# A change to a kernel

A Trainium2 kernel in raw Bass. Each change is traced through the code before it is run; then its result is given, and at the end why.

## The inputs

From the reference program:

~~~python
kernel_name = 'mk_xattn_seq_d1_seqx_r4_d6b856'
~~~

The reference program's inputs, by name, type and shape:

~~~text
x: float32 [16, 256, 320]
ctx_2048: float32 [16, 256, 512]
fside_Bx4x4_0: float32 [16, 4, 4]
L0_xattn_w_q: float32 [320, 320]
L0_xattn_w_k: float32 [512, 320]
L0_xattn_w_v: float32 [512, 320]
L0_xattn_w_k_ip: float32 [512, 320]
L0_xattn_w_v_ip: float32 [512, 320]
L0_xattn_w_out: float32 [320, 320]
L0_xattn_b_out: float32 [320]
~~~

## The kernel

This version passes the check below. Parts that the changes do not touch are left out, as marked.

~~~python
import numpy as np
import concourse.bass as bass
from concourse import mybir
from contextlib import ExitStack
B, S, D, C = 16, 256, 320, 512
H, DH = 20, 16
NIP = 4
KEYS = 256
TEXT = KEYS - 2 * NIP
NSP = KEYS - TEXT
GRID = 16
NEG = -10000.0
PAIRS = H // 2
GB = 2
GROUPS = B // GB
GT = GB * S
QUADS = H // 4
OC = -(-H // 8)
SCALE = DH ** -0.5
P = 128
XC, CC = 3, C // P
OT = S // P
MT_ROWS = [128, 128, 64]
TAIL = MT_ROWS[2]
VW = 2 * D
HEAD = 64
MASKS = 1 + NIP
KINDS = 4
MAX_AT = (7, 15)
# ... lines 30 to 36 stand in the diff
    ALU = mybir.AluOpType
    ACT = mybir.ActivationFunctionType
    AX = mybir.AxisListType
    q_parts = nc.dram_tensor("q_parts", [2, D, B * S], f32, kind="Internal").ap()
    k_parts = nc.dram_tensor("k_parts", [2, D, B * KEYS], f32, kind="Internal").ap()
    v_rows = nc.dram_tensor("v_rows", [B, 2, P, D], f32, kind="Internal").ap()
    v_sp_rows = nc.dram_tensor("v_sp_rows", [B, NSP, D], f32, kind="Internal").ap()
    aux_rows = nc.dram_tensor("aux_rows", [B, 2 * DH, S], f32, kind="Internal").ap()
    max_rows = nc.dram_tensor("max_rows", [2, 32, S], f32, kind="Internal").ap()
    kaux_rows = nc.dram_tensor("kaux_rows", [2 * DH, KEYS], f32, kind="Internal").ap()
    ctx = ExitStack()
    with ctx:
        def sb(name, shape, dt=f32):
            return ctx.enter_context(nc.sbuf_tensor(name, shape, dt))
        def sem(name):
            return ctx.enter_context(nc.semaphore(name))
# ... lines 53 to 55 left out
        o_all = sb("o_all", [P, 2 * SLOTS * S + 3 * OC * S])
        o_turned = sb("o_turned", [P, SLOTS * 2 * S])
        inv_cols = sb("inv_cols", [P, SLOTS, 2 * S // 32])
        v_cur = sb("v_cur", [P, 2, 3, VW])
        x_all = sb("x_all", [P, 6 * S])
        out_sb = sb("out_sb", [P, OT, D])
        wo_sb = sb("wo_sb", [P, OC, D])
        bias_sb = sb("bias_sb", [P, D])
        max_cols = sb("max_cols", [P, 2, 2, 32], f32r)
        row_buf = sb("row_buf", [P, 2, 2 * 32])
        x_hi = sb("x_hi", [P, XC, GT], f32r)
        x_lo = sb("x_lo", [P, 2, GT], f32r)
        wq_hl = sb("wq_hl", [P, XC, 2 * D], f32r)
# ... lines 69 to 80 stand in the diff
        raw = sb("raw", [P, XC * GT])
        sp_ctx_hl = stack2[:, 0:2 * CC * P].rearrange("p (s c n) -> p s c n", s=2, c=CC)
        q_stacks = [q_stack[:, 0, :], q_stack[:, 1, :], stack2[:, 0:PAIRS * S]]
        k_stacks = [k_stack[:, 0, :], k_stack[:, 1, :], stack2[:, PAIRS * S:PAIRS * (S + KEYS)]]
        flat_q = q_stack[:, :, :].rearrange("p a n -> p (a n)")
        wkip_hl = flat_q[:, 0:2 * CC * D].rearrange("p (s c n) -> p s c n", s=2, c=CC)
        wvip_hl = flat_q[:, 2 * CC * D:4 * CC * D].rearrange("p (s c n) -> p s c n", s=2, c=CC)
        o_raw = o_all[:, 0:2 * SLOTS * S].rearrange("p (k n) -> p k n", k=SLOTS)
        at = 2 * SLOTS * S
# ... lines 90 to 96 stand in the diff
            return cols.rearrange("p (c n) -> p c n", c=XC)
        flat_p = probs[:, :, :].rearrange("p a n -> p (a n)")
        wkip_raw, wvip_raw, wk_raw = (
            flat_p[:, i * CC * D:(i + 1) * CC * D].rearrange("p (c n) -> p c n", c=CC) for i in range(3))
        vsp_out = flat_p[:, 2 * CC * D:2 * CC * D + D]
# ... lines 102 to 111 stand in the diff
        score_t = bank("score_t", 2)
        score_q = bank("score_q", 4)
        pv = bank("pv", 1)
# ... lines 115 to 125 left out
        def out_bank(b, t):
            return score_t[:, 0:D] if b == B - 1 and t else pj[:, 0:D]
        def score_pair(b, p):
# ... lines 129 to 136 stand in the diff
        ld = {n: sem("loaded_" + n) for n in ("sp", "wkip", "wvip", "wq", "wk", "wv", "small", "boxes")}
        w_high = sem("w_high")
        w_low = sem("w_low")
        x_loaded, c_loaded = sem("x_loaded"), [sem("c_loaded0"), sem("c_loaded1")]
        x_high, c_high = sem("x_high"), sem("c_high")
        x_split, c_split = sem("x_split"), sem("c_split")
        x_tail = sem("x_tail")
        tile_ready = sem("tile_ready")
        hi_done, lo_done = sem("hi_done"), sem("lo_done")
        tail_step = sem("tail_step")
        v_evac = sem("v_evac")
# ... lines 148 to 154 stand in the diff
        covered_ready = sem("covered_ready")
        kaux_stored, kaux_loaded = sem("kaux_stored"), sem("kaux_loaded")
        aux_stored = sem("aux_stored")
        stack_loaded = [sem(f"stack_loaded{w}") for w in range(3)]
        v_loaded, v_spread = sem("v_loaded"), sem("v_spread")
        vsp_loaded = [sem("vsp_loaded0"), sem("vsp_loaded1")]
# ... lines 161 to 167 stand in the diff
        turned, inv_done, scaled = sem("turned"), sem("inv_done"), sem("scaled")
        biased = sem("biased")
        o_added = sem("o_added")
        o_ready = sem("o_ready")
        out_ready, out_done, out_stored = sem("out_ready"), sem("out_done"), sem("out_stored")
        def wide(w, s):
# ... lines 174 to 179 stand in the diff
        def values_of(par, kind, h):
            return v_cur[:, par, kind, 2 * DH * h:2 * DH * (h + 1)]
# ... lines 182 to 184 left out
        def q_cols(w, p, e, a, n):
            return q_stacks[w][HEAD * e:HEAD * e + HEAD, p * S + a:p * S + a + n]
        def k_cols(w, p, e, a, n):
            return k_stacks[w][HEAD * e:HEAD * e + HEAD, p * KEYS + a:p * KEYS + a + n]
        def rows_of(stack, kind):
            return stack[kind::KINDS, :].rearrange("p (a n) -> p a n", a=PAIRS).bitcast(f32)
        def turned_blocks(n):
            k = n % SLOTS
            return o_turned[:, k * 2 * S:(k + 1) * 2 * S].rearrange("p (j n) -> p j n", n=32)
        slot = lambda u, p: (PAIRS * u + p) % 4
        def there(b):
# ... lines 196 to 206 stand in the diff
                eng.wait_ge(v_evac, 4 * g + j - 2)
            else:
                eng.wait_ge(lo_done, 6 * g + (j if j < 3 else j - 4) + 1)
        block = ctx.enter_context(nc.Block())
        @block.sync
        def _(sp):
            def rows(a):
                return a.rearrange("(c p) n -> p c n", p=P)
            def load_wq():
                sp.dma_start(wq_raw[:, 0:2, :], rows(wq[0:256, :])).then_inc(ld["wq"], 16)
# ... lines 217 to 223 stand in the diff
                    sp.wait_ge(c_split, 2 * g)
                else:
                    sp.wait_ge(c_split, 2 * g + 1)
                sp.dma_start(c_raw(g, h), rows(ctxT[h * 256:h * 256 + 256, g * GT:(g + 1) * GT]))\
                    .then_inc(c_loaded[h], 16)
            def load_x(g):
                need(sp, x_tail, g)
                if g >= 2:
                    sp.wait_ge(c_split, 2 * g + 2)
                cols = slice(g * GT, (g + 1) * GT)
                sp.dma_start(x_raw(g)[:, 0:2, :], rows(xT[0:256, cols])).then_inc(x_loaded, 16)
                for at in (0, 64):
                    sp.dma_start(x_raw(g)[at:at + 64, 2, :], xT[256:320, cols]).then_inc(x_loaded, 16)
            def store_tile(n):
                g, j = n // TILES, n % TILES
                if 3 <= j < 7:
                    t = j - 3
                    sp.wait_ge(v_evac, 4 * g + t + 1)
                    dst = v_rows.rearrange("b k p n -> (b k) p n")[2 * GB * g + t]
                    sp.dma_start(dst, v_out[:, t % 2, :]).then_inc(v_stored[t % 2], 16)
                else:
# ... lines 245 to 281 stand in the diff
            def load_q(b, j):
                src = q_parts[j // 2, :, b * S:(b + 1) * S].rearrange("(a er) n -> er a n", a=PAIRS)
                sp.dma_start(rows_of(q_stacks[b % 3], j), src).then_inc(stack_loaded[b % 3], 16)
            def load_aux(b):
                sp.dma_start(rows_of(q_stacks[b % 3], KINDS - 1),
                             aux_rows[b].unsqueeze(1).broadcast_to([2 * DH, PAIRS, S])).then_inc(stack_loaded[b % 3], 16)
            def load_k(b, j):
                src = k_parts[j % 2, :, b * KEYS:(b + 1) * KEYS].rearrange("(a er) n -> er a n", a=PAIRS)
                sp.dma_start(rows_of(k_stacks[b % 3], j), src).then_inc(stack_loaded[b % 3], 16)
            def load_stack_k(b):
                for r in range(3):
                    sp.wait_ge(qk_stored[r], 32 * (2 * (b // GB) + 1))
                for j in range(3):
                    load_k(b, j)
            def load_stack_q(b):
                for r in range(3):
                    sp.wait_ge(qk_stored[r], 32 * (2 * (b // GB) + 2))
                for j in range(3):
                    load_q(b, j)
                load_aux(b)
            def load_values(b):
                for r in range(2):
                    sp.wait_ge(v_stored[r], 32 * (b // GB + 1))
                need(sp, v_spread, 2 * b)
                sp.dma_start(v_stage[:, :, :], v_rows[b].rearrange("k p n -> p k n")).then_inc(v_loaded, 16)
                sp.dma_start(slots(b % 2, 2)[0][P - NSP:P], v_sp_rows[b].rearrange("p (h n) -> p h n", h=H))\
                    .then_inc(vsp_loaded[b % 2], 16)
            def load_residual(b):
                sp.dma_start(x_res[:, b % 2, :, :], rows(x[b * S:(b + 1) * S, :])).then_inc(xr_loaded[b % 2], 16)
            def store_out(b):
                sp.wait_ge(out_done, OT * (b + 1))
                sp.dma_start(rows(out[b * S:(b + 1) * S, :]), out_sb[:, :, :]).then_inc(out_stored, 16)
# ... lines 314 to 339 stand in the diff
                if host and t % 2 and g + 1 < GROUPS:
                    load_c(g + 1, 0)
                if ahead:
                    need(sp, st_ready, PAIRS * t)
                    load_stack_k(t + 2)
                if next_:
                    need(sp, pv_ready, QUADS * t)
                    load_values(t + 1)
                if there(t - 2):
# ... lines 349 to 354 stand in the diff
                    load_stack_q(t + 2)
                if next_:
                    store_rows(t + 1, 0)
                if host:
                    store_tile(5 * (t + 4) + 1)
                if next_:
                    load_rows(t + 1, 0)
                if host and t % 2 and g + 1 < GROUPS:
                    load_c(g + 1, 1)
                if host:
                    store_tile(5 * (t + 4) + 2)
# ... lines 366 to 372 stand in the diff
                sp.wait_ge(out_done, OT * (B - 1) + t + 1)
                at = (B - 1) * S + t * P
                sp.dma_start(out[at:at + P, :], out_sb[:, t, :]).then_inc(out_stored, 16)
            sp.wait_ge(out_stored, 16 * (B - 1 + OT))
        @block.gpsimd
        def _(pool):
            pool.dma_start(boxes[:, :], bbox).then_inc(ld["boxes"], 16)
            pool.dma_start(grid_sb, grid).then_inc(ld["boxes"], 16)
            pool.dma_start(kaux_rows, kaux).then_inc(kaux_stored, 16)
            pool.dma_start(text_mask[:, :], vones).then_inc(ld["boxes"], 16)
            pool.memset(v_cur[:, :, 2, :], 0.0).then_inc(preset, 1)
            pool.memset(max_cols[:, :, :, :].bitcast(f32), 0.0).then_inc(preset, 1)
            pool.memset(zeros[:, :], 0.0).then_inc(preset, 1)
            pool.memset(o_norm_t[:, :, :, :], 0.0).then_inc(preset, 1)
            pool.wait_ge(ld["boxes"], 48)
            pool.wait_ge(preset, 4)
            aux_of = aux_rows.rearrange("b (e r) n -> b e r n", e=2)
            for e in range(2):
                pool.dma_start(aux_of[:, e, MASKS:DH, :], zeros[:, :].unsqueeze(1).broadcast_to(
                    [B, DH - MASKS, S])).then_inc(aux_stored, 16)
            pool.wait_ge(mask_done, 1)
# ... lines 394 to 400 stand in the diff
                for kind in (1, 2):
                    pool.tensor_scalar(slots(par, kind)[1], slots(par, 0)[1], text_mask[:, kind - 1:kind], None,
                                       ALU.mult).then_inc(preset, 1)
            pool.wait_ge(ld["wvip"], 16)
            pool.wait_ge(kaux_stored, 16)
# ... lines 406 to 417 stand in the diff
                pool.wait_ge(v_loaded, 16 * (b + 1))
                need(pool, pv_ready, QUADS * (b - 1))
# ... lines 420 to 422 left out
            def normalise(b):
                u = b % 2
                pool.wait_ge(xr_loaded[u], 8 * (b - u) + 16)
                pool.tensor_tensor(x_res[:, u, :, :], x_res[:, u, :, :],
                                   bias_sb[:, :].unsqueeze(1).broadcast_to([P, OT, D]), ALU.add).then_inc(biased, 1)
                for k in range(QUADS):
# ... lines 429 to 433 left out
                    pool.tensor_tensor(out, out, inv_cols[:, n % SLOTS, :].unsqueeze(2).broadcast_to(
                        [P, 2 * S // 32, DH]), ALU.mult).then_inc(scaled, 1)
                    pool.wait_ge(scaled, n + 1)
                    need(pool, o_ready, OC * (b - 1) + k // 2 + 1)
                    half = (k % 2) * DH
                    pool.tensor_tensor(o_norm_t[:, k // 2, :, half:half + DH], out[:, 0:S // 32, :],
                                       out[:, S // 32:, :], ALU.add).then_inc(o_added, 1)
            spread_values(0)
            pool.wait_ge(ld["small"], 32)
# ... lines 443 to 445 left out
        def _(act):
            def high(dst, src, loaded, value):
                act.wait_ge(loaded, value)
# ... lines 449 to 455 stand in the diff
                act.wait_ge(x_loaded, 48 * (g + 1))
                need(act, tile_ready, TILES * g)
# ... lines 458 to 464 stand in the diff
                    out, src = v_out[:, t % 2, :], tile_bank(n)[:, 0:D]
                    if t % 2:
                        nc.scalar.activation(out, src, ACT.Copy, scale=text_mask[:, 0:1]).then_inc(v_evac, 1)
                    else:
                        nc.scalar.activation(out, src, ACT.Copy).then_inc(v_evac, 1)
# ... lines 470 to 477 stand in the diff
                nc.scalar.activation(narrow(w, 0), raw[:, :, 2 * P:D], ACT.Copy).then_inc(w_high, 1)
            high_parts(wk_hl, wk_raw, ld["wk"], 16)
            for h in range(2):
# ... lines 481 to 510 stand in the diff
                need(act, turned, n + 1 - SLOTS)
                nc.scalar.activation(o_raw[:, n % SLOTS, :], pv[:, :], ACT.Copy).then_inc(o_evac, 1)
            def batch(t):
                g = (t + 4) // 2
                for p in range(PAIRS):
                    if there(t):
                        act.wait_ge(st_ready, PAIRS * t + p + 1)
                        if p % 2 == 0:
# ... lines 519 to 525 stand in the diff
                        if there(t + off):
# ... lines 527 to 532 stand in the diff
            act.wait_ge(sp_stored, 16)
            for t in range(B + 1):
                batch(t)
        @block.vector
        def _(dve):
# ... lines 538 to 542 left out
            def box_masks():
                dve.wait_ge(ld["boxes"], 48)
# ... lines 545 to 556 left out
            def low(dst, raw, hi):
                n_low[0] += 1
                dve.wait_ge(w_high, n_low[0])
                nc.vector.tensor_tensor(dst, raw, hi.bitcast(f32), ALU.subtract).then_inc(w_low, 1)
# ... lines 561 to 565 left out
            def split_x(g):
                dve.wait_ge(x_high, g + 1)
                nc.vector.tensor_tensor(x_lo[:, :, :], x_raw(g)[:, 0:2, :], x_hi[:, 0:2, :].bitcast(f32),
                                        ALU.subtract).then_inc(x_split, 1)
                nc.vector.tensor_tensor(x_hi[64:128, 2, :], x_raw(g)[64:128, 2, :],
                                        x_hi[64:128, 2, :].bitcast(f32), ALU.subtract).then_inc(x_tail, 1)
            def tile(n):
                g, j = n // TILES, n % TILES
                if 3 <= j < 7:
                    return
# ... lines 576 to 582 stand in the diff
                    dve.wait_ge(tail_step, 2 * g + j // 3 + 1)
                    nc.vector.tensor_tensor(low_part, tile_bank(n)[0:r, :], tail_rest[:, :], ALU.add)\
                        .then_inc(lo_done, 1)
# ... lines 586 to 591 stand in the diff
                    need(dve, rows_turned, 2 * b + h - 1)
                dve.wait_ge(sq_ready, PAIRS * b + p + 1)
                both = score_pair(b, p)
                nc.vector.tensor_reduce(out=max_cols[:, h, :, at:at + 4:2].rearrange("p t e -> p e t"),
                                        in_=both[:, :, :, 0:TEXT], op=ALU.max, axis=AX.X, negate=True)
                nc.vector.tensor_reduce(out=max_cols[:, h, :, at + 1:at + 4:2].rearrange("p t e -> p e t"),
                                        in_=both[:, :, :, TEXT:KEYS], op=ALU.max, axis=AX.X, negate=True)\
# ... lines 599 to 605 stand in the diff
                n_low[0] += 1
                dve.wait_ge(w_high, n_low[0])
                nc.vector.tensor_tensor(wide(w, 1), raw[:, :, 0:2 * P], wide(w, 0).bitcast(f32), ALU.subtract)
                nc.vector.tensor_tensor(narrow(w, 1), raw[:, :, 2 * P:D], narrow(w, 0).bitcast(f32), ALU.subtract)\
                    .then_inc(w_low, 1)
            low_parts(wk_hl, wk_raw)
            for h in range(2):
                split_c(0, h)
            box_masks()
# ... lines 615 to 639 stand in the diff
                dve.wait_ge(o_evac, n + 1)
                need(dve, o_added, n + 1 - SLOTS)
# ... lines 642 to 644 left out
                nc.vector.reciprocal(inv_cols[:, n % SLOTS, :], turned_blocks(n)[:, :, DH]).then_inc(inv_done, 1)
            def turn_back(b, c):
                dve.wait_ge(o_added, QUADS * b + min(2 * c + 2, QUADS))
                if c == 0:
                    need(dve, out_ready, OT * (b - 1))
                nc.vector.transpose(o_norm[:, b % 2, c, :].rearrange("p (j n) -> p j n", n=32),
                                    o_norm_t[:, c, :, :]).then_inc(o_ready, 1)
            def finish(b, t):
                dve.wait_ge(out_ready, OT * b + t + 1)
                if t == 0:
                    need(dve, out_stored, 16 * b)
# ... lines 656 to 658 left out
            def batch(t):
                g = (t + 4) // 2
                for p in range(PAIRS):
                    if there(t + 1):
# ... lines 663 to 669 stand in the diff
                        if there(t + off):
                            turn_back(t + off, c)
# ... lines 672 to 677 left out
                    if hosted(t) and t % 2 and g + 1 < GROUPS and p in SPLIT_C_LO:
                        split_c(g + 1, SPLIT_C_LO[p])
                    if hosted(t) and t % 2 == 0 and p == SPLIT_X_LO:
# ... lines 681 to 685 left out
        def _(pe):
# ... lines 687 to 691 left out
            def wide_tile(out, w, m, c, x_hi_, x_lo_, start, stop):
                cols = slice(m * P, m * P + P)
# ... lines 694 to 706 left out
            def k_tile(g, m, out):
# ... lines 708 to 712 left out
                last.then_inc(tile_ready, 1)
            def v_tile(g, t, out):
# ... lines 715 to 718 left out
                last.then_inc(tile_ready, 1)
            def q_tile(g, m, out):
                for c in range(XC):
                    x_, ends = (x_hi[:, c, :], x_lo[:, c, :] if c < 2 else None), (c == 0, c == XC - 1)
                    last = wide_tile(out, wq_hl, m, c, *x_, *ends) if m < 2 else narrow_tile(out, wq_hl, c, *x_, *ends)
                last.then_inc(tile_ready, 1)
            def query_scores(b, p):
                n = PAIRS * b + p
# ... lines 727 to 730 left out
                if p == 0 or not double(b):
                    need(pe, max_done, n)
# ... lines 733 to 739 stand in the diff
                        tile_freed(pe, TILES * GROUPS - back)
                for tile in range(2):
                    for e in range(2):
                        last = mm(score_bank(b, p, e)[:, tile * KEYS:(tile + 1) * KEYS],
                                  q_cols(b % 3, p, e, tile * P, P), k_cols(b % 3, p, e, 0, KEYS), start=True, stop=True)
                last.then_inc(sq_ready, 1)
# ... lines 746 to 759 stand in the diff
                elif j < 7:
# ... lines 761 to 768 stand in the diff
                    for c in range(CC):
                        last = three(ksp_out[m][0:r, :], wkip_hl[:, 0, c, m * P:m * P + r],
# ... lines 771 to 776 stand in the diff
                                 wvip_hl[:, 0, c, :], wvip_hl[:, 1, c, :], c == 0, c == CC - 1)
                last.then_inc(vsp_ready, 1)
# ... lines 779 to 788 stand in the diff
            pe.wait_ge(mask_done, 1)
            def key_scores(b, p):
                if b == 0 and p == 0:
                    pe.wait_ge(max_done, PAIRS)
                if p % HALF == 0:
                    pe.wait_ge(rows_loaded[p // HALF], 16 * (b + 1))
                if b < B - 1 or p == 0:
                    need(pe, exp_done, PAIRS * b + p)
                elif p == 1:
                    pe.wait_ge(max_done, PAIRS * B)
                else:
                    pe.wait_ge(exp_done, PAIRS * b + p - 1)
# ... lines 801 to 806 left out
            def values(b, k):
# ... lines 808 to 812 left out
                pe.wait_ge(exp_done, PAIRS * b + 2 * (k + 1))
                for kind in range(3):
                    tile = min(kind, 1)
                    for t in range(4):
                        a = (t % 2) * 2 * S + tile * S
                        at = S if kind == 2 else 0
# ... lines 819 to 822 left out
            def project_out(b, t, c):
                if t == 0:
                    pe.wait_ge(o_ready, OC * b + c + 1)
                if c == 0:
                    need(pe, out_done, OT * b + (t if b < B - 1 else 0))
                last = mm(out_bank(b, t), o_norm[:, b % 2, c, t * P:t * P + P], wo_sb[:, c, :],
                          start=c == 0, stop=c == OC - 1)
# ... lines 830 to 838 stand in the diff
                    if there(t):
                        key_scores(t, p)
# ... lines 841 to 843 left out
                        if there(t + off):
                            values(t + off, k)
# ... lines 846 to 853 stand in the diff
VALUES[0] = [(QUADS - 1, -1)]
EVACUATE = {2: [(0, 0)], 4: [(1, 0)], 6: [(2, 0)], 8: [(3, 0)], 0: [(4, -1)]}
# ... lines 856 to 862 left out
_INS = ["x", "xT", "ctxT", "ctx_sp", "bbox", "wq", "wk", "wv", "wk_ip", "wv_ip", "wo", "bias",
# ... lines 864 to 909 left out
~~~

## The check

Each version is built for the chip and then run in the instruction-level simulator with its race detector on. The run must end, and the outputs must be finite and agree with the reference within bounds. A version can fail by a data race, a semaphore race, a deadlock, NaN or inf, wrong values, a read of memory that it has not written, or a refusal by the build. The simulator fills memory that was never written with NaN and refuses most reads of bytes that still belong to an earlier tile.

## Change 1, to the kernel above

~~~diff
--- before.py
+++ after.py
@@ -30,7 +30,8 @@
 HALF = PAIRS // 2
 SLOTS = 3
 TILES = 10
-LONE = 15
+LONE = 12
+FIRST = [0, 1, 2, 7, 8, 9, 3, 4, 5, 6]
 LAST_HOST = B - 5
 def xattn(nc, x, xT, ctxT, ctx_sp, bbox, wq, wk, wv, wk_ip, wv_ip, wo, bias, grid, kaux, vones, out):
     f32, f32r = mybir.dt.float32, mybir.dt.float32r
@@ -69,12 +70,11 @@
         wk_hl = sb("wk_hl", [P, CC, 2 * D], f32r)
         wv_hl = sb("wv_hl", [P, 2, CC, D], f32r)
         qk_out = sb("qk_out", [P, 3, 2, GT], f32r)
-        tail_rest = sb("tail_rest", [MT_ROWS[2], GT])
         v_out = sb("v_out", [P, 2, D])
         v_stage = sb("v_stage", [P, 2, D])
         text_mask = sb("text_mask", [P, 2 + B])
         boxes = sb("boxes", [B * NIP, 4])
-        zeros = sb("zeros", [B, S])
+        ksp_parts = sb("ksp_parts", [P, 2, XC, P], f32r)
         stack2 = sb("stack2", [P, PAIRS * (S + KEYS)], f32r)
         c_hi = sb("c_hi", [P, CC, GT], f32r)
         c_lo = sb("c_lo", [P, CC, GT], f32r)
@@ -90,7 +90,7 @@
         o_norm = o_all[:, at:at + 2 * OC * S].rearrange("p (u c n) -> p u c n", u=2, c=OC)
         o_norm_t = o_all[:, at + 2 * OC * S:at + 3 * OC * S].rearrange("p (c j n) -> p c j n", c=OC, n=32)
         def c_raw(g, h):
-            cols = o_all[:, at:at + 2 * GT] if g < 2 and h == 1 else raw[:, 0:2 * GT]
+            cols = o_all[:, at:at + 2 * GT] if g < 3 and h == 1 else raw[:, 0:2 * GT]
             return cols.rearrange("p (c n) -> p c n", c=2)
         def x_raw(g):
             cols = o_all[:, 0:XC * GT] if g < 2 else raw[:, :]
@@ -102,10 +102,13 @@
         wq_raw, wv_raw = (v_cur[:, i, 0:2, :].rearrange("p k n -> p (k n)")[:, 0:n * D].rearrange(
             "p (c n) -> p c n", c=n) for i, n in ((0, XC), (1, CC)))
         sp_raw = o_turned[:, 2 * XC * P:2 * XC * P + CC * P].rearrange("p (c n) -> p c n", c=CC)
-        ksp_parts = o_turned[:, 0:2 * XC * P].bitcast(f32r).rearrange("p (s m n) -> p s m n", s=2, m=XC)
+        tail_rest = qk_out[TAIL:P, 2, 0, :].bitcast(f32)
+        first_q = [flat_p[:, at:at + 2 * GT].bitcast(f32r).rearrange("p (s n) -> p s n", s=2)
+                   for at in (2 * CC * D + 2 * D - 128, 0, CC * D)]
         x_res = x_all[:, 0:2 * OT * D].rearrange("p (u t n) -> p u t n", u=2, t=OT)
         parts = x_all[0:B * NIP, :].rearrange("p (k n) -> p k n", k=6)
         grid_sb, inside, box_mask, dummy_mask = parts[:, 0:2, :], parts[:, 2, :], parts[:, 3, :], parts[0:B, 4, :]
+        zeros = parts[0:B, 5, :]
         box_sum = text_mask[0:B * NIP, 2:2 + B]
         def bank(name, n):
             return ctx.enter_context(nc.psum_tensor(name, [P, n * 512], f32))
@@ -129,8 +132,16 @@
             return score_both(b, p).rearrange("p (e t n) -> p e t n", e=2, t=2)
         lone_banks = [pj[:, :], pv[:, :], score_t[:, 0:512], score_t[:, 512:1024], score_q[:, 1536:2048]]
         host_banks = [score_q[:, 1024:1536], score_q[:, 1536:2048]]
+        def place(n):
+            return FIRST.index(n) if n < TILES else n
+        def bank_of(n):
+            return place(n) % 5 if n < LONE else 5 - n % 2
         def tile_bank(n):
-            return lone_banks[n % 5] if n < LONE else host_banks[n % 2]
+            return lone_banks[place(n) % 5] if n < LONE else host_banks[n % 2]
+        def bank_before(n):
+            order = FIRST + list(range(TILES, TILES * GROUPS))
+            earlier = [m for m in order[:place(n)] if bank_of(m) == bank_of(n)]
+            return earlier[-1] if earlier else None
         ksp_out = [score_q[:, 0:P], score_q[:, 512:512 + P], score_q[:, 0:P]]
         vsp_psum = score_q[:, 1024:1024 + D]
         covered = score_q[0:B, 512 + P:512 + P + S]
@@ -148,7 +159,7 @@
         qk_stored = [sem(f"qk_stored{r}") for r in range(3)]
         v_stored = [sem("v_stored0"), sem("v_stored1")]
         ksp_ready, ksp_hi, ksp_lo = sem("ksp_ready"), sem("ksp_hi"), sem("ksp_lo")
-        ksp_stored = sem("ksp_stored")
+        k_filled = sem("k_filled")
         vsp_ready, vsp_done = sem("vsp_ready"), sem("vsp_done")
         sp_stored = sem("sp_stored")
         preset, mask_step, mask_done = sem("preset"), sem("mask_step"), sem("mask_done")
@@ -161,7 +172,7 @@
         xr_loaded = [sem("xr_loaded0"), sem("xr_loaded1")]
         sq_ready, max_done = sem("sq_ready"), sem("max_done")
         rows_turned = sem("rows_turned")
-        rows_stored = sem("rows_stored")
+        rows_stored, first_stored = sem("rows_stored"), sem("first_stored")
         rows_loaded = [sem("rows_loaded0"), sem("rows_loaded1")]
         st_ready, exp_done = sem("st_ready"), sem("exp_done")
         pv_ready, o_evac = sem("pv_ready"), sem("o_evac")
@@ -174,6 +185,8 @@
             return w[:, :, 2 * P * s:2 * P * s + 2 * P]
         def narrow(w, s):
             return w[:, :, 4 * P + TAIL * s:4 * P + TAIL * s + TAIL]
+        def qk_slot(g, j):
+            return first_q[j - 3] if g == 0 and j >= 3 else qk_out[:, j % 3, :, :]
         def need(eng, s, value):
             if not isinstance(value, int) or value > 0:
                 eng.wait_ge(s, value)
@@ -196,11 +209,14 @@
             return 0 <= b < B
         def hosted(t):
             return -1 <= t <= LAST_HOST
+        def tile_made(t, p):
+            if t == -1:
+                return LONE + p - 1 if 1 <= p <= 15 - LONE + 5 else None
+            return 5 * (t + 4) + p // 2 if hosted(t) and p % 2 else None
         def tile_due(t, p):
-            if p % 2:
-                return None
-            n = 5 * (t + 4) + p // 2 - 1
-            return n if (hosted(t) if p else hosted(t - 1)) else None
+            if t == -1 and p == 0:
+                return LONE - 1
+            return tile_made(t, p - 1) if p else tile_made(t - 1, PAIRS - 1)
         def tile_freed(eng, n):
             g, j = n // TILES, n % TILES
             if 3 <= j < 7:
@@ -217,7 +233,7 @@
                 for at in (0, 64):
                     sp.dma_start(wq_raw[at:at + 64, 2, :], wq[256:320, :]).then_inc(ld["wq"], 16)
             def load_c(g, h):
-                if g < 2:
+                if g < 3:
                     need(sp, c_split, 2 * g + h - 1)
                 elif h == 0:
                     need(sp, x_tail, g if g > 2 else 0)
@@ -245,37 +261,36 @@
                     store_qk(g, j if j < 3 else j - 4)
             def store_qk(g, j):
                 m, r, ring = j % 3, MT_ROWS[j % 3], j % 3
-                src = qk_out[0:r, ring, :, :].bitcast(f32)
-                sp.wait_ge(lo_done, 6 * g + j + 1)
+                src = qk_slot(g, j)[0:r].bitcast(f32)
+                if j >= 3:
+                    sp.wait_ge(lo_done, 6 * g + j + 1)
+                else:
+                    sp.wait_ge(k_filled, 3 * g + j + 1)
+                parts = q_parts if j >= 3 else k_parts
                 for s in range(2):
-                    if j >= 3:
-                        sp.dma_start(q_parts[s, m * P:m * P + r, g * GT:(g + 1) * GT], src[:, s, :])\
-                            .then_inc(qk_stored[ring], 16)
-                    else:
-                        dst = k_parts[s].rearrange("p (b n) -> p b n", n=KEYS)[
-                            m * P:m * P + r, g * GB:(g + 1) * GB, 0:TEXT]
-                        sp.dma_start(dst, src[:, s].rearrange("p (b n) -> p b n", b=GB)[:, :, 0:TEXT])\
-                            .then_inc(qk_stored[ring], 16)
+                    sp.dma_start(parts[s, m * P:m * P + r, g * GT:(g + 1) * GT], src[:, s, :])\
+                        .then_inc(qk_stored[ring], 16)
             def store_rows(b, h):
                 sp.wait_ge(rows_turned, 2 * b + h + 1)
                 sp.dma_start(max_rows[h].rearrange("r (t i n) -> i r t n", t=2, i=4),
                              row_buf[:, h, :].rearrange("p (t n) -> p t n", t=2)).then_inc(rows_stored, 16)
             def load_rows(b, h):
-                sp.wait_ge(rows_stored, 16 * (2 * b + h + 1))
+                sp.wait_ge(rows_stored, 16 * (2 * b + h))
                 dst = q_stacks[b % 3][2 * DH - 1::2 * DH, h * HALF * S:(h + 1) * HALF * S]
                 sp.dma_start(dst.rearrange("p (a n) -> p a n", a=HALF).bitcast(f32),
                              max_rows[h][0:4 * HALF, :].rearrange("(a x) n -> x a n", x=4)).then_inc(rows_loaded[h], 16)
             sp.dma_start(wk_raw, rows(wk)).then_inc(ld["wk"], 16)
             for h in range(2):
                 load_c(0, h)
-            sp.dma_start(wv_raw, rows(wv)).then_inc(ld["wv"], 16)
             load_x(0)
-            sp.dma_start(wq_raw[:, 0:2, :], rows(wq[0:256, :])).then_inc(ld["wq"], 16)
-            for at in (0, 64):
-                sp.dma_start(wq_raw[at:at + 64, 2, :], wq[256:320, :]).then_inc(ld["wq"], 16)
+            load_wq()
             sp.dma_start(sp_raw, rows(ctx_sp)).then_inc(ld["sp"], 16)
             sp.dma_start(wkip_raw, rows(wk_ip)).then_inc(ld["wkip"], 16)
+            sp.dma_start(wv_raw, rows(wv)).then_inc(ld["wv"], 16)
             sp.dma_start(wvip_raw, rows(wv_ip)).then_inc(ld["wvip"], 16)
+            for h in range(2):
+                load_c(1, h)
+            load_x(1)
             def load_small():
                 sp.dma_start(wo_sb[:, :, :], rows(wo)).then_inc(ld["small"], 16)
                 sp.dma_start(bias_sb[:, :], bias.broadcast_to([P, D])).then_inc(ld["small"], 16)
@@ -314,26 +329,31 @@
             def lone(first, last):
                 for n in range(first, last):
                     store_tile(n)
-            lone(0, 5)
-            for h in range(2):
-                load_c(1, h)
-            lone(5, 7)
-            load_x(1)
+            lone(0, 3)
             lone(7, 10)
-            sp.wait_ge(ksp_stored, 96)
             load_stack_k(0)
+            store_tile(3)
             sp.wait_ge(aux_stored, 96)
             load_stack_q(0)
-            lone(10, 12)
+            lone(4, 7)
+            for h in range(2):
+                load_c(2, h)
+            lone(10, LONE - 1)
             sp.wait_ge(sp_stored, 16)
-            load_small()
-            lone(12, 14)
+            def first_batch():
+                load_stack_k(1)
+                load_stack_q(1)
+                store_tile(LONE - 1)
+                load_values(0)
+                for n in range(LONE, 19):
+                    store_tile(n)
+                store_rows(0, 1)
             def batch(t):
                 host, next_, ahead = hosted(t), there(t + 1), there(t + 2)
                 g = (t + 4) // 2
                 if t >= 0:
                     load_rows(t, 1)
-                if hosted(t - 1) or t == -1:
+                if hosted(t - 1):
                     store_tile(5 * (t + 4) - 1)
                 if host and t % 2 == 0:
                     load_x(g)
@@ -349,6 +369,8 @@
                     store_out(t - 2)
                 if t >= 0:
                     load_residual(t)
+                if t == 0:
+                    load_small()
                 if host:
                     store_tile(5 * (t + 4))
                 if ahead:
@@ -366,7 +388,8 @@
                     store_tile(5 * (t + 4) + 3)
                 if next_:
                     store_rows(t + 1, 1)
-            for t in range(-1, B):
+            first_batch()
+            for t in range(B):
                 batch(t)
             store_out(B - 2)
             for t in range(OT):
@@ -394,7 +417,7 @@
             for e in range(2):
                 pool.dma_start(aux_of[:, e, 1:MASKS, :], box_mask).then_inc(aux_stored, 16)
                 pool.dma_start(aux_of[:, e, 0, :], dummy_mask).then_inc(aux_stored, 16)
-            pool.wait_ge(w_low, 3)
+            pool.wait_ge(w_low, 5)
             for par in range(2):
                 pool.memset(slots(par, 0)[1], 1.0).then_inc(preset, 1)
                 pool.wait_ge(preset, 5 + 3 * par)
@@ -406,12 +429,6 @@
             for w in range(3):
                 pool.dma_start(rows_of(k_stacks[w], KINDS - 1),
                                kaux_rows.unsqueeze(1).broadcast_to([2 * DH, PAIRS, KEYS])).then_inc(kaux_loaded, 16)
-            for m, r in enumerate(MT_ROWS):
-                pool.wait_ge(ksp_lo, m + 1)
-                for s in range(2):
-                    pool.dma_start(k_parts[s, m * P:m * P + r, :].rearrange("p (b n) -> p b n", b=B)[:, :, TEXT:KEYS],
-                                   ksp_parts[0:r, s, m, :].rearrange("p (b n) -> p b n", b=B).bitcast(f32))\
-                        .then_inc(ksp_stored, 16)
             pool.wait_ge(vsp_done, 1)
             pool.dma_start(v_sp_rows.rearrange("b p n -> (b p) n"), vsp_out[:, :]).then_inc(sp_stored, 16)
             def spread_values(b):
@@ -449,7 +466,7 @@
                 nc.scalar.activation(dst, src, ACT.Copy).then_inc(w_high, 1)
             def split_c(g, h):
                 if h == 0:
-                    need(act, tile_ready, TILES * (g - 1) + 7)
+                    need(act, tile_ready, TILES if g == 1 else TILES * (g - 1) + 7 if g else 0)
                 act.wait_ge(c_loaded[h], 16 * (g + 1))
                 nc.scalar.activation(c_hi[:, 2 * h:2 * h + 2, :], c_raw(g, h), ACT.Copy).then_inc(c_high, 1)
             def split_x(g):
@@ -458,7 +475,7 @@
                 nc.scalar.activation(x_hi[:, :, :], x_raw(g), ACT.Copy).then_inc(x_high, 1)
             def tile(n):
                 g, j = n // TILES, n % TILES
-                act.wait_ge(tile_ready, n + 1)
+                act.wait_ge(tile_ready, place(n) + 1)
                 if 3 <= j < 7:
                     t = j - 3
                     need(act, v_stored[t % 2], 16 * (2 * g + t // 2))
@@ -470,8 +487,11 @@
                 else:
                     j = j if j < 3 else j - 4
                     r = MT_ROWS[j % 3]
-                    need(act, qk_stored[j % 3], 32 * (2 * g + j // 3))
-                    nc.scalar.activation(qk_out[0:r, j % 3, 0, :], tile_bank(n)[0:r, :], ACT.Copy).then_inc(hi_done, 1)
+                    if g == 0 and j >= 3:
+                        act.wait_ge(w_low, [1, 4, 6][j - 3])
+                    else:
+                        need(act, qk_stored[j % 3], 32 * (2 * g + j // 3))
+                    nc.scalar.activation(qk_slot(g, j)[0:r, 0, :], tile_bank(n)[0:r, :], ACT.Copy).then_inc(hi_done, 1)
             def high_parts(w, raw, loaded, value):
                 act.wait_ge(loaded, value)
                 nc.scalar.activation(wide(w, 0), raw[:, :, 0:2 * P], ACT.Copy)
@@ -481,30 +501,36 @@
                 split_c(0, h)
             tile(0)
             split_x(0)
-            high(wv_hl[:, 0], wv_raw, ld["wv"], 16)
             high_parts(wq_hl, wq_raw, ld["wq"], 48)
+            high(sp_ctx_hl[:, 0], sp_raw, ld["sp"], 16)
+            high(wkip_hl[:, 0], wkip_raw, ld["wkip"], 16)
             tile(1)
             tile(2)
-            high(sp_ctx_hl[:, 0], sp_raw, ld["sp"], 16)
-            high(wkip_hl[:, 0], wkip_raw, ld["wkip"], 16)
-            high(wvip_hl[:, 0], wvip_raw, ld["wvip"], 16)
-            for n in range(3, 5):
-                tile(n)
+            high(wv_hl[:, 0], wv_raw, ld["wv"], 16)
             for m, r in enumerate(MT_ROWS):
                 act.wait_ge(ksp_ready, m + 1)
                 nc.scalar.activation(ksp_parts[0:r, 0, m, :], ksp_out[m][0:r, :], ACT.Copy).then_inc(ksp_hi, 1)
-            act.wait_ge(vsp_ready, 1)
-            nc.scalar.activation(vsp_out, vsp_psum, ACT.Copy).then_inc(vsp_done, 1)
-            for n in range(5, 7):
+            high(wvip_hl[:, 0], wvip_raw, ld["wvip"], 16)
+            for n in range(7, 10):
+                tile(n)
+            split_x(1)
+            for n in range(3, 7):
                 tile(n)
             for h in range(2):
                 split_c(1, h)
-            for n in range(7, 10):
+            act.wait_ge(vsp_ready, 1)
+            nc.scalar.activation(vsp_out, vsp_psum, ACT.Copy).then_inc(vsp_done, 1)
+            for n in range(TILES, LONE - 1):
                 tile(n)
-            tile(10)
-            split_x(1)
-            for n in range(11, 14):
-                tile(n)
+            def store_first_rows():
+                act.wait_ge(rows_turned, 1)
+                act.dma_start(max_rows[0].rearrange("r (t i n) -> i r t n", t=2, i=4),
+                              row_buf[:, 0, :].rearrange("p (t n) -> p t n", t=2)).then_inc(first_stored, 16)
+            def load_first_rows():
+                act.wait_ge(first_stored, 16)
+                dst = q_stacks[0][2 * DH - 1::2 * DH, 0:HALF * S]
+                act.dma_start(dst.rearrange("p (a n) -> p a n", a=HALF).bitcast(f32),
+                              max_rows[0][0:4 * HALF, :].rearrange("(a x) n -> x a n", x=4)).then_inc(rows_loaded[0], 16)
             def evacuate(b, k):
                 n = QUADS * b + k
                 act.wait_ge(pv_ready, n + 1)
@@ -519,7 +545,7 @@
                             need(act, pv_ready, QUADS * t + (p - 4) // 2 + 1)
                         nc.scalar.activation(probs[:, slot(t % 2, p), :], key_bank(t, p), ACT.Exp, scale=SCALE)\
                             .then_inc(exp_done, 1)
-                    n = tile_due(t, p) if t >= 0 or p else LONE - 1
+                    n = tile_due(t, p)
                     if n is not None:
                         tile(n)
                     for k, off in EVACUATE.get(p, ()):
@@ -527,6 +553,10 @@
                             evacuate(t + off, k)
                     if hosted(t) and t % 2 and g + 1 < GROUPS and p in SPLIT_C_HI:
                         split_c(g + 1, SPLIT_C_HI[p])
+                    if t == -1 and p == 6:
+                        store_first_rows()
+                    if t == -1 and p == 9:
+                        load_first_rows()
                     if hosted(t) and t % 2 == 0 and p == SPLIT_X_HI:
                         split_x(g)
             batch(-1)
@@ -576,7 +606,7 @@
                 j = j if j < 3 else j - 4
                 r = MT_ROWS[j % 3]
                 dve.wait_ge(hi_done, 6 * g + j + 1)
-                high_part, low_part = qk_out[0:r, j % 3, 0, :].bitcast(f32), qk_out[0:r, j % 3, 1, :]
+                high_part, low_part = qk_slot(g, j)[0:r, 0, :].bitcast(f32), qk_slot(g, j)[0:r, 1, :]
                 if j % 3 == 2:
                     nc.vector.tensor_tensor(tail_rest[:, :], tile_bank(n)[TAIL:P, :], high_part, ALU.subtract)\
                         .then_inc(tail_step, 1)
@@ -586,6 +616,14 @@
                 else:
                     nc.vector.tensor_tensor(low_part, tile_bank(n)[0:r, :], high_part, ALU.subtract)\
                         .then_inc(lo_done, 1)
+                if j < 3 and g:
+                    fill(g, j)
+            def fill(g, m):
+                r, w = MT_ROWS[m], GB * NSP
+                nc.vector.tensor_copy(
+                    qk_out[0:r, m, :, :].rearrange("p s (b n) -> p s b n", b=GB)[:, :, :, TEXT:KEYS],
+                    ksp_parts[0:r, :, m, g * w:(g + 1) * w].rearrange("p s (b n) -> p s b n", b=GB))\
+                    .then_inc(k_filled, 1)
             def maxima(b, p):
                 h, at = p // HALF, 4 * (p % HALF)
                 if at == 0:
@@ -599,7 +637,9 @@
                     .then_inc(max_done, 1)
             def turn(b, h):
                 dve.wait_ge(max_done, PAIRS * b + HALF * (h + 1))
-                need(dve, rows_stored, 16 * (2 * b + h - 1))
+                if b == 1 and h == 0:
+                    dve.wait_ge(first_stored, 16)
+                need(dve, rows_stored, 16 * (2 * b + h - 2))
                 nc.vector.transpose(row_buf[:, h, :].rearrange("p (t n) -> p t n", t=2),
                                     max_cols[:, h, :, :].bitcast(f32)).then_inc(rows_turned, 1)
             def low_parts(w, raw):
@@ -615,25 +655,26 @@
             tile(0)
             dummy_masks()
             split_x(0)
-            low(wv_hl[:, 1], wv_raw, wv_hl[:, 0])
             low_parts(wq_hl, wq_raw)
+            low(sp_ctx_hl[:, 1], sp_raw, sp_ctx_hl[:, 0])
+            low(wkip_hl[:, 1], wkip_raw, wkip_hl[:, 0])
             tile(1)
             tile(2)
-            low(sp_ctx_hl[:, 1], sp_raw, sp_ctx_hl[:, 0])
-            low(wkip_hl[:, 1], wkip_raw, wkip_hl[:, 0])
-            low(wvip_hl[:, 1], wvip_raw, wvip_hl[:, 0])
+            low(wv_hl[:, 1], wv_raw, wv_hl[:, 0])
             for m, r in enumerate(MT_ROWS):
                 dve.wait_ge(ksp_hi, m + 1)
                 nc.vector.tensor_tensor(ksp_parts[0:r, 1, m, :], ksp_out[m][0:r, :],
                                         ksp_parts[0:r, 0, m, :].bitcast(f32), ALU.subtract).then_inc(ksp_lo, 1)
+                dve.wait_ge(ksp_lo, m + 1)
+                fill(0, m)
+            low(wvip_hl[:, 1], wvip_raw, wvip_hl[:, 0])
+            for n in range(7, 10):
+                tile(n)
+            split_x(1)
             for h in range(2):
                 split_c(1, h)
-            for n in range(7, 10):
+            for n in range(TILES, LONE - 1):
                 tile(n)
-            tile(10)
-            split_x(1)
-            tile(11)
-            tile(12)
             dve.wait_ge(preset, 4)
             def invert(b, k):
                 n = QUADS * b + k
@@ -663,7 +704,7 @@
                         maxima(t + 1, p)
                     if p % HALF == HALF - 1 and there(t + 1):
                         turn(t + 1, p // HALF)
-                    n = tile_due(t, p) if t >= 0 or p else None
+                    n = tile_due(t, p)
                     if n is not None:
                         tile(n)
                     for c, off in TURN_BACK.get(p, ()):
@@ -733,7 +774,7 @@
                 elif n - 1 > 0:
                     pe.wait_ge(max_done, n - 1)
                 if p == 1 and b == 0:
-                    for n_t in (12, 13):
+                    for n_t in FIRST[7:9]:
                         tile_freed(pe, n_t)
                 if p == 1 and b == LAST_HOST + 2:
                     for back in (1, 2):
@@ -746,14 +787,11 @@
             def tile(n):
                 g, j = n // TILES, n % TILES
                 if g < 1 and j in (0, 3, 7):
-                    pe.wait_ge(w_low, {0: 1, 3: 2, 7: 3}[j])
+                    pe.wait_ge(w_low, {0: 1, 3: 5, 7: 2}[j])
                 if j == 7:
                     pe.wait_ge(x_tail, g + 1)
-                if n < LONE:
-                    if n >= 5:
-                        tile_freed(pe, n - 5)
-                else:
-                    tile_freed(pe, n - (1 if n == LONE else 2))
+                if bank_before(n) is not None:
+                    tile_freed(pe, bank_before(n))
                 out = tile_bank(n)
                 if j < 3:
                     k_tile(g, j, out)
@@ -761,8 +799,8 @@
                     v_tile(g, j - 3, out)
                 else:
                     q_tile(g, j - 7, out)
-            def special():
-                pe.wait_ge(w_low, 5)
+            def special_keys():
+                pe.wait_ge(w_low, 4)
                 for m, r in enumerate(MT_ROWS):
                     if m == 2:
                         pe.wait_ge(ksp_lo, 1)
@@ -771,6 +809,7 @@
                                      wkip_hl[:, 1, c, m * P:m * P + r], sp_ctx_hl[:, 0, c, :],
                                      sp_ctx_hl[:, 1, c, :], c == 0, c == CC - 1)
                     last.then_inc(ksp_ready, 1)
+            def special_values():
                 pe.wait_ge(w_low, 6)
                 for c in range(CC):
                     last = three(vsp_psum, sp_ctx_hl[:, 0, c, :], sp_ctx_hl[:, 1, c, :],
@@ -779,10 +818,13 @@
             tile(0)
             pe.wait_ge(mask_step, 4)
             mm(covered, box_sum, inside, start=True, stop=True).then_inc(covered_ready, 1)
-            for n in range(1, 5):
+            for n in (1, 2):
                 tile(n)
-            special()
-            for n in range(5, LONE):
+            special_keys()
+            for n in FIRST[3:]:
+                tile(n)
+            special_values()
+            for n in range(TILES, LONE):
                 tile(n)
             pe.wait_ge(ksp_lo, 3)
             pe.wait_ge(vsp_done, 1)
@@ -830,9 +872,10 @@
                 if c == OC - 1:
                     last.then_inc(out_ready, 1)
             def batch(t):
+                if t == 1:
+                    pe.wait_ge(ld["small"], 32)
                 if t == 0:
-                    pe.wait_ge(ld["small"], 32)
-                    for back in range(1, 6):
+                    for back in (1, 2):
                         tile_freed(pe, LONE - back)
                     pe.wait_ge(preset, 10)
                 for p in range(PAIRS):
@@ -846,8 +889,9 @@
                     for m, k in (OUT if t < B else LAST_OUT).get(p, ()):
                         if there(t - 1):
                             project_out(t - 1, m, k)
-                    if hosted(t) and p % 2:
-                        tile(5 * (t + 4) + p // 2)
+                    n = tile_made(t, p)
+                    if n is not None:
+                        tile(n)
             for t in range(-1, B + 1):
                 batch(t)
 VALUES = {p: [((p - 2) // 2, 0)] for p in range(2, PAIRS, 2)}
~~~

### Trace

1. Hunks in order.
- LONE becomes 12; `FIRST` reorders group 0.
- `tail_rest` and `zeros` lose their own tensors; `ksp_parts` gets one.
- `c_raw(2,1)` moves to o_all.
- `first_q` aliases probs; `tail_rest` aliases qk_out[64:128, 2, 0]; `zeros` aliases parts slot 5.
- `place`, `bank_of` and `bank_before` are new.
- Semaphores: `ksp_stored` goes, `k_filled` and `first_stored` come.
- `qk_slot`, `tile_made` and `tile_due` change.
- SP: `store_qk` writes full k columns, `load_rows` counts one store less, the prologue is reordered, and `first_batch` is added.
- Pool: w_low wait 5; special-key stores removed.
- ACT: new order, new guard for q tiles of group 0, first row store and load.
- DVE: `fill`, new order, `turn` waits.
- PE: w_low values, bank waits, special split in two, later `small` wait.

2. Weight order. ACT highs and DVE lows both run wk, wq, sp, wkip, wv, wvip, so w_low is 1 to 6. PE waits 1 for tile 0, 2 for tile 7, 4 for special keys, 5 for tile 3 and 6 for special values. Pool's wait of 5 covers wq_raw and wv_raw in v_cur. These values match.

3. `first_q` bytes. CC*D = 1280, so the ranges are 3072..4096, 0..1024 and 1280..2304. They lie over wk_raw (2560..3840), wkip_raw (0..1280) and wvip_raw (1280..2560). The guards `[1, 4, 6]` are exactly the lows of wk, wkip and wvip. vsp_out is 2560..2880 and is untouched. Reuse by exp in batch 0 comes after `load_stack_q(0)` has waited 64 on every qk_stored, through stack loads, scores and maxima. This aliasing closes.

4. Other aliases. wkip_hl fills q_stacks[0] (2560 columns). `load_stack_q(0)` comes after tile 9's lo_done, and PE ran special_keys before tile 9. wvip_hl fills q_stacks[1]; `load_stack_q(1)` follows `sp.wait_ge(sp_stored, 16)`. `tail_rest` uses partitions 64..127 of ring 2, while high, low, fill and store use 0..63. The subtract and the add each have one PSUM and one SBUF input, so the Trainium skill's rule about two SBUF inputs in different quadrants (Vector engine page) is not met. zeros occupies x_all 1280..1536, past x_res (0..1280); whether box_masks uses slot 5 is left out.

5. c_raw and x_raw. c_raw(2,1) is o_all 1536..2560, in o_norm, consumed in batch -1 before turn_back(0). load_c(2,0) waits c_split 3 and load_c(2,1) waits 4. load_x(2) waits c_split 6. These close.

6. Banks. Places run 0,1,2,7,8 on banks 0..4, then 9,3,4,5,6 on banks 0..4. Tile 9 waits tile 0, tile 3 waits 1, tile 4 waits 2, tile 5 waits 7, tile 6 waits 8. Tiles 10 and 11 take pj and pv. Tile 12 takes score_q 1024 after vsp_done; tile 13 takes score_q 1536 after tile 6. score_t last holds tiles 4 and 5, which is `FIRST[7:9]`. Batch 0 waits for tiles 11 and 10. The ksp banks are score_q 0 and 1; m = 2 waits ksp_lo 1; dummy_masks precedes w_low 2 on DVE, so its read of covered is over. No collision is found.

7. Is there a cycle at ACT's `split_x(1)`, which waits tile_ready 10 before ACT evacuates tiles 3..6? PE needs only tiles 0, 1, 2, 7 and 8 freed to finish tile 6, and ACT has handled those. No cycle.

8. Batch -1. `tile_made(-1, p)` gives 12..19 for p = 1..8; `tile_due` gives 11 at p = 0 and 12..19 at p = 2..9. SP stores 11, 12..18, then 19 in batch(0). split_c(2,0) on ACT waits tile_ready 17, meaning tile 16 at PE p = 5, which needs tile 14 evacuated at ACT p = 4. If SPLIT_C_HI named p below 4 this would hang; its values are left out, so nothing is concluded.

9. Rows. store_rows(0,1) raises rows_stored to 16; load_rows(0,1) waits 16; load_rows(1,0) waits 32 after store_rows(1,0). ACT's first load follows first_stored 16, and rows_turned 1 implies the stack was loaded. DVE's turn(1,0) waits first_stored. This closes.

10. `fill`. For group 0 it waits ksp_lo m+1, a real wait before reading what DVE wrote. For g ≥ 1, ksp_parts is long complete. Columns g*8..g*8+8 split into 2 batches of 4 fit TEXT:KEYS (8 wide)?
NSP = KEYS - TEXT = 8, so w = 16 and each batch has 8 columns. This corrects the count just given; the shapes agree. The low write followed by fill on the same columns is a write after a write on one in-order engine with no read between.

11. qk_stored. Ring r in group 0 gets four increments of 16: `store_qk(0, r)` for s = 0, 1 and `store_qk(0, r+3)` for s = 0, 1. SP issues `lone(0, 3)`, then `lone(7, 10)`, then `load_stack_k(0)`, which waits
`sp.wait_ge(qk_stored[r], 32 * (2 * (b // GB) + 1))`, that is 32.
Must the k stores have landed before the q stores are issued? Before the change, ACT's evacuation of tile 7 did `need(act, qk_stored[j % 3], 32 * (2 * g + j // 3))` = 32. That put both k stores before hi_done 4, lo_done 4 and the q store, so 32 could only mean the k stores.

12. After the change, group 0 with j ≥ 3 takes `act.wait_ge(w_low, [1, 4, 6][j - 3])` instead. Search for another edge: the q store waits lo_done 4..6, which needs hi_done 4..6, tile_ready 4..6 (places 3..5), w_low, x_tail, and lo_done 1 for tile 9's bank. None of these waits qk_stored. The k store waits k_filled, which orders its issue, not its completion. SP itself waits on nothing of qk_stored between the two groups of stores.

13. So at the wait of 32 all four stores of a ring may be in flight. 16 from k s = 0 and 16 from q s = 0, or partial counts of all four, can satisfy it while k s = 1 is still writing k_parts[1]. The Trainium skill's DMA page says completion is not FIFO per issuing engine, and that two DMAs in flight on one semaphore can pass a wait early. `load_k(0, j)` then reads k_parts with no order against the k store: a wait met by different increments, and a read of DRAM behind it.

14. load_stack_q(0) and all q waits of group 0 take the full 64, so they are sound. Tile 10 waits 64, restoring the discipline for group 1. load_values(0) waits 32 on v_stored[r], and group 1's v stores come later on SP. Only load_stack_k(0) is exposed.

15. Weighing. Banks, aliases and row counts close. The possible hang of step 8 rests on a constant not printed. The ambiguous wait of step 11 exists on every schedule as a missing order, even if timing usually hides it, and is the first fault a race detector would meet. The forecast is a semaphore race on qk_stored at load_stack_k(0), with the reservation that a detector treating one queue's completions as ordered would let it through.

Verdict before the run: it fails with a semaphore race (chance of passing: 27 in 100).

### Result

The version failed with a semaphore race.

~~~text
SemaphoreRace: SP (I-93) waits for semaphore $123 qk_stored0 >= 32, which can be met by SP (I-74) (incremented it to 16), SP (I-75) (incremented it to 32) and also by SP (I-83) (incremented it to 48), SP (I-84) (incremented it to 64): on hardware the wait may pass after either.
~~~

## Trying a fix

Steps 11 to 13 found it: the wait for `qk_stored0` >= 32 is SP I-93 in `load_stack_k(0)`, I-74 and I-75 are the k stores and I-83 and I-84 the q stores. A repair must put each ring's q stores behind both k completions.

~~~diff
--- before.py
+++ after.py
@@ -267,4 +267,6 @@
                 else:
                     sp.wait_ge(k_filled, 3 * g + j + 1)
+                if g == 0 and j >= 3:
+                    sp.wait_ge(qk_stored[ring], 32)
                 parts = q_parts if j >= 3 else k_parts
                 for s in range(2):
~~~

Only the two k stores of a ring can meet the new wait, and the q stores are issued after it, so their increments are ordered after those that `load_stack_k(0)` counts. No k store depends on a later SP step, so no cycle appears. Later groups keep ACT's guard. The risks are faults hidden behind this one: the unprinted split points in batch -1 and the use of parts slot 5 in `box_masks`. A pass is more likely than not. Chance of passing: 69 in 100.

The patched version failed with a data race.

~~~text
RaceCondition: Single-core race (core 0)
WRITE(qk_out) without proper synchronization with prior op READ(qk_out) which is DVE instruction #37, but this WRITE is only synchronized with DVE instructions through #36.
Prior Instruction I-2394 : DVE TensorTensor wait:S[hi_done]>=7 out=[dt.float32r@qk_out_set+512:[[3072, 128], [1, 512]]] in=[dt.float32@pj_set:[[512, 128], [1, 512]], dt.float32@qk_out_set:[[3072, 128], [1, 512]]] op=AluOpType.subtract  update:S[lo_done]++1
Current Instruction I-2395 : DVE TensorCopy out=[dt.float32r@qk_out_set+248:[[3072, 128], [256, 4], [1, 8]]] in=[dt.float32r@ksp_parts_set+16:[[768, 128], [384, 2], [1, 16]]]  update:S[k_filled]++1
~~~

### A second try, on top of the first

The first fault is gone: `qk_stored0` is no longer named, and another fault that it hid now shows. I-2394 is the low subtract of tile 10: it waits `hi_done` >= 7, reads the high part from `qk_out` and raises `lo_done`. I-2395 is `fill(1, 0)`, which the change placed directly behind it. It writes eight columns from 248 in each of four blocks, high and low, so it overwrites bytes that the subtract reads, and low bytes that it writes. The message calls the read DVE instruction #37 and the write synchronized only through #36. Step 10 took engine order as enough. In group 0 the wait on `ksp_lo` already covers the earlier subtract; for `g` >= 1 nothing does. A wait inside `fill` for `lo_done` >= 6g + m + 1 supplies it for every later group and all three rings, and matches the increments of `tile`.

~~~diff
--- before.py
+++ after.py
@@ -623,4 +623,5 @@
             def fill(g, m):
                 r, w = MT_ROWS[m], GB * NSP
+                dve.wait_ge(lo_done, 6 * g + m + 1)
                 nc.vector.tensor_copy(
                     qk_out[0:r, m, :, :].rearrange("p s (b n) -> p s b n", b=GB)[:, :, :, TEXT:KEYS],
~~~

`lo_done` rises six times per group in the order of rings, k before q, so the count names the subtract or the tail add just before each `fill`. That instruction is ahead on the same engine, so no deadlock arises, and group 0 finds its counts reached. `tail_rest` is rewritten only behind synchronized readers. What remains open is the later schedule: the unprinted split points of batch -1 and the left-out mask lines. Chance of passing: 72 in 100.

The patched version passed the check.

The runs confirm that both races are gone in the simulator; the patched version was not run on a chip. The patch cures both faults. The first try's "must put each ring's q stores behind both k completions" is false: a separate semaphore for group 0's q stores would also separate the counts. The patch gives up any overlap between the k and q stores of one ring in group 0. The wait in `fill` is redundant for group 0. The second try's "for `g` >= 1 nothing does" is too wide: for ring 2 the wait on `tail_step` ahead of the add already covers the subtract, so there the new wait only puts `fill` behind the add's write of the low part.

## Why change 1 failed

The rule for the stores comes from the Trainium skill's DMA page: completion is not FIFO per issuing engine, and two DMAs in flight on one semaphore can pass a wait early. Before the change, ACT's `need(act, qk_stored[j % 3], 32 * (2 * g + j // 3))` held tile 7's evacuation, and with it the q store, until the k stores had landed. A chip would be exposed too, since `load_k` could read `k_parts` early (not run).

The second fault has its own rule, as the check applies it to compute instructions such as these two: a write over bytes that an earlier one reads must be ordered behind that instruction's completion, on one engine as well as across two. The checker does not take DVE's queue order for it. Before the change there was no `fill`: `ksp_parts` went to `k_parts` through Pool's own stores, and the k stores left out the last columns. The next write of a ring slot then came from ACT, behind `qk_stored`. Whether a chip would show the second race was not run.

The trace in hindsight. The forecast was right about the first fault, and steps 11 to 13, which hold, decided it. Step 10 missed the second one: it looked at the low write followed by `fill`, found "no read between" and closed on "one in-order engine". The low subtract itself reads the high part that `fill` overwrites, and the second run objected. Its count of "2 batches of 4" it corrected itself. Step 8's possible hang, resting on the left-out values of `SPLIT_C_HI`, did not occur: the patched version ran to its end with those lines untouched. Step 4 left slot 5 in `box_masks` unseen, and the passing run reported nothing there. Step 15's reservation about a detector that orders one queue's completions is answered: all four increments are on SP and it objected.

To carry over. When a change moves some DMA stores to new buffers and drops their slot-free wait, check whether that wait also kept their increments apart from earlier ones on the same semaphore, and recheck every intermediate count waited on. When it adds a write over bytes that an earlier instruction of the same engine reads, see that a wait covers that instruction's completion, and add one where none does.
